# A change to a kernel

A Trainium2 kernel in raw Bass. Each change is traced through the code before it is run; then its result is given, and at the end why.

## The inputs

From the reference program:

~~~python
kernel_name = 'mk_adj_preln_d2_adj_r2_659172'
_drawn_inputs = setup_inputs
def setup_inputs(seed: int=0):
    np.random.seed(seed)
    _w = jnp.asarray
    def _rec_inputs():
        import jax
        import jax.numpy as jnp
        _gk = jax.random.key(seed)
        x = -0.0005207 + 1.001 * jax.random.normal(jax.random.fold_in(_gk, 1), (8192, 128), jnp.float32)
        _a = jax.random.bernoulli(jax.random.fold_in(_gk, 2), 0.00195312, (8192, 8192))
        _a = jnp.logical_or(_a, jnp.swapaxes(_a, -1, -2))
        _a = jnp.logical_or(_a, jnp.eye(8192, dtype=bool))
        _af = _a.astype(jnp.float32)
        adj = _af
        return (x, adj)
    x, adj = _rec_inputs()
    def _L0_gnn_setup():
        import jax, jax.numpy as jnp
        import numpy as np
        N = 4096
        D = 128
        ALPHA = 0.2
        NEG_INF = -9000000000000000.0
        key = jax.random.key(seed)
        k1, k2, k3, k4, k5, k6 = jax.random.split(key, 6)
        inputs = jax.random.normal(k1, (N, D), dtype=jnp.float32)
        adj = (jax.random.uniform(k2, (N, N)) < 32.0 / N).astype(jnp.float32)
        adj = jnp.maximum(adj, jnp.eye(N, dtype=jnp.float32))
        cmt_weight = jax.random.uniform(k3, (N, 1), dtype=jnp.float32)
        W = jax.random.normal(k4, (D, D), dtype=jnp.float32) * (1.0 / np.sqrt(D))
        a1 = jax.random.normal(k5, (D, 1), dtype=jnp.float32) * 0.1
        a2 = jax.random.normal(k6, (D, 1), dtype=jnp.float32) * 0.1
        return {'inputs': inputs, 'adj': adj, 'cmt_weight': cmt_weight, 'W': W, 'a1': a1, 'a2': a2}
    _L0_gnn_all = _L0_gnn_setup()
    _L0_gnn_in = {k: v for k, v in _L0_gnn_all.items() if k in ('cmt_weight', 'W', 'a1', 'a2')}
    del _L0_gnn_all
    def _L1_gnn_setup():
        import jax, jax.numpy as jnp
        import numpy as np
        N = 10000
        D = 128
        F = 128
        K = F // 8
        key = jax.random.key(seed)
        k1, k2, k3, k4, k5 = jax.random.split(key, 5)
        h = jax.random.normal(k1, (N, D), dtype=jnp.float32)
        adj = jax.random.uniform(k2, (N, N), dtype=jnp.float32)
        W1 = jax.random.normal(k3, (D, K), dtype=jnp.float32) * 0.05
        W2 = jax.random.normal(k4, (K, D, F), dtype=jnp.float32) * 0.05
        b = jax.random.normal(k5, (K, F), dtype=jnp.float32) * 0.05
        return {'h': h, 'adj': adj, 'W1': W1, 'W2': W2, 'b': b}
    _L1_gnn_all = _L1_gnn_setup()
    _L1_gnn_in = {k: v for k, v in _L1_gnn_all.items() if k in ('W1', 'W2', 'b')}
    del _L1_gnn_all
    return {'x': x, 'adj': adj, 'L0_gnn_cmt_weight': _L0_gnn_in['cmt_weight'], 'L0_gnn_W': _L0_gnn_in['W'], 'L0_gnn_a1': _L0_gnn_in['a1'], 'L0_gnn_a2': _L0_gnn_in['a2'], 'L1_gnn_W1': _L1_gnn_in['W1'], 'L1_gnn_W2': _L1_gnn_in['W2'], 'L1_gnn_b': _L1_gnn_in['b']}
def setup_inputs(seed=0):
    import zlib
    import numpy as np
    out = dict(_drawn_inputs(seed))
    spreads = {}
    factors = {'L0_gnn_a1': 6.427, 'L1_gnn_b': 6.357}
    for name, (base, spread) in spreads.items():
        noise = np.random.default_rng([zlib.crc32(name.encode()), seed]).standard_normal(out[name].shape)
        drawn = base * np.exp(spread * noise) if base else spread * noise
        out[name] = jnp.asarray(drawn.astype(out[name].dtype))
    for name, factor in factors.items():
        out[name] = (out[name] * factor).astype(out[name].dtype)
    return out
~~~

## The kernel

This version passes the check below. Parts that the changes do not touch are left out, as marked.

~~~python
from contextlib import ExitStack
import concourse.bass as bass
from concourse import mybir
FP32 = mybir.dt.float32
BF16 = mybir.dt.bfloat16
FP32R = mybir.dt.float32r
U8 = mybir.dt.uint8
U16 = mybir.dt.uint16
ALU = mybir.AluOpType
ACT = mybir.ActivationFunctionType
AX = mybir.AxisListType
EPS = 1e-5
SLOPE = 0.2
EDGE = 64.0
def build(nc, x, adj, W, a1, a2, W1, W2, b, out):
    N, D = x.shape
    K = W1.shape[1]
    P = 128
    T = 8
    BLK = P * T
    NB = N // BLK
    NT = NB * T
    C = T // 2
    HB = 512
    IT = NB // 2
    HT = T // 2
    assert NB == T and BLK == 2 * HB and D == P
    adj_v = adj.rearrange("(i p t) n -> i p t n", p=P, t=T)
    x_v = x.rearrange("(i p t) f -> i p t f", p=P, t=T)
    out_v = out.rearrange("(i p t) f -> i p t f", p=P, t=T)
    zrow_d = nc.dram_tensor("zrow_d", [NT, P], FP32).ap()
    maskT_d = nc.dram_tensor("maskT_d", [NB, NB, P, C * BLK], U16).ap()
    msg_d = nc.dram_tensor("msg_d", [P, NT, 2 * D], FP32R).ap()
    keep_d = nc.dram_tensor("keep_d", [P, NT, 2 * D], FP32).ap()
    credit_d = nc.dram_tensor("credit_d", [1, P], FP32).ap()
    ctx = ExitStack()
    with ctx:
        def sb(name, shape, dt=FP32):
            return ctx.enter_context(nc.sbuf_tensor(name, shape, dt))
        def bank(name):
            return ctx.enter_context(nc.psum_tensor(name, [P, HB], FP32))
        def sem(name):
            return ctx.enter_context(nc.semaphore(name))
        adj_sb = sb("adj_sb", [P, 4, HT * BLK])
        wh_mask = sb("wh_mask", [P, NT * (D + 2) + BLK * T // 2])
        mt = sb("mt", [P, 2, C, BLK], U16)
        msgs_at = nc.sbuf_base - 4 * (NT * (D + 2) + BLK * T // 2 + C * BLK)
        msgs = nc.alloc_sbuf_tensor_at("msgs", [P, NT, 2, D], FP32R, offset=msgs_at)
        mask32 = sb("mask32", [P, 2, 2, BLK], FP32R)
        p_sb = sb("p_sb", [P, 4, BLK])
        prod = sb("prod", [P, K, D])
        zb = sb("zb", [P, 2, BLK])
        ut = sb("ut", [P, T, D + 1])
        small = sb("small", [P, HB + D])
        wcat = sb("wcat", [P, K * D + K + D])
        wx_sb = sb("wx_sb", [P, D + 2])
        a12 = sb("a12", [P, 2])
        ident = sb("ident", [P, P])
        ident16 = sb("ident16", [P, P], BF16)
        zeros16 = sb("zeros16", [P, P], BF16)
        ones = sb("ones", [P, P])
        eps = sb("eps", [P, 1])
        xt = sb("xt", [P, T, D])
        keep = sb("keep", [P, 2, 2 * D])
        msg = sb("msg", [P, 2, 2 * D], FP32R)
        msg32 = sb("msg32", [P, D])
        xn = sb("xn", [P, D])
        hT = sb("hT", [P, D])
# ... lines 69 to 74 left out
        bcol = sb("bcol", [P, NT])
        qcol = sb("qcol", [P, NT])
        zcol = sb("zcol", [P, NT])
        ext = sb("ext", [P, 2])
# ... lines 79 to 86 left out
        empty = sb("empty", [P, T])
        rden = sb("rden", [P, T])
        whx = wh_mask[:, 0:NT * (D + 2)].rearrange("p (n f) -> p n f", f=D + 2)
        wh = whx[:, :, 0:D]
        fcol = whx[:, :, D:D + 2]
        w_sb = wx_sb[:, 0:D]
        wa = wx_sb[:, D:D + 2]
        m8 = wh_mask[:, NT * (D + 2):].bitcast(U8).rearrange("p (s t n) -> p s t n", s=2, t=T)
        mtb = mt[:, :, :, :].rearrange("p s c n -> p (s c n)").bitcast(U8)\
            .rearrange("p (s c n b) -> p s c n b", s=2, c=C, b=2)
        tr_sb = small[:, 0:D]
        hrep = small[:, D:2 * D]
        zT = small[0:NT, 2 * D:3 * D]
        b_sb = small[0:K, 3 * D:4 * D]
        w1T = small[0:K, HB:HB + D]
        xn8 = p_sb[:, 0:2, :].rearrange("p s (t f) -> p s t f", f=D)
        hT4 = zb[:, :, :].rearrange("p s (g n) -> p s g n", g=2)
        zdiag = prod[:, 0:T, :]
        stat8 = p_sb[:, 3, 0:NT * 6].rearrange("p (t s) -> p t s", s=6)
        mv8 = p_sb[:, 3, NT * 6:NT * 8].rearrange("p (t s) -> p t s", s=2)
        std8 = p_sb[:, 3, NT * 8:NT * 9]
        rstd8 = p_sb[:, 3, NT * 9:NT * 10]
        masks = adj_sb[:, :, :].rearrange("p s n -> p (s n)").bitcast(U8)\
            .rearrange("p (s i c n b) -> p s i c n b", s=4, i=2, c=C, b=2)
        masks_w = adj_sb[:, :, :].rearrange("p s n -> p (s n)").bitcast(U16)\
            .rearrange("p (s i w) -> p s i w", s=4, i=2)
        keeps = p_sb[:, :, :].rearrange("p s (n f) -> p (s n) f", f=2 * D)
        yT = prod[:, :, :].rearrange("p k f -> p (k f)")
        outs = zb[:, :, :].rearrange("p s (n f) -> p (s n) f", f=D)
        mt_ps = [bank("mt_ps0"), bank("mt_ps1")]
        ot_ps = [bank("ot_ps0"), bank("ot_ps1"), bank("ot_ps2")]
        hw_ps = [bank("hw_ps0"), bank("hw_ps1")]
        u_ps = ot_ps[2]
        h_ps = bank("h_ps")
        zbf = zb[:, :, :].rearrange("p s n -> p (s n)")
        acc_ps = [*mt_ps, *ot_ps[0:2]]
        y_ps = [*hw_ps, u_ps, h_ps]
        ROW = D + 1
        GROUPS = [(0, 3), (3, 6), (6, 8)]
        NODE = h_ps[:, D:D + K]
        BIAS = h_ps[:, D + K:D + K + D]
        par_in = sem("par_in")
        w2_in = sem("w2_in")
        x_in = [sem(f"x_in{i}") for i in range(NB)]
        consts = sem("consts")
        setup_pe = sem("setup_pe")
        setup_act = sem("setup_act")
# ... lines 134 to 149 left out
        adj_in = [sem(f"adj_in{q}") for q in range(4)]
        adj_cast = [sem(f"adj_cast{q}") for q in range(4)]
        turned = sem("turned")
        evicted = sem("evicted")
        mt_stored = [sem("mt_stored0"), sem("mt_stored1")]
        p_ready = sem("p_ready")
# ... lines 156 to 196 left out
        PERIOD = 7
        ORDER = (5, 0, 1, 2, 3, 4, 6, 7)
        def on_dve(first, t, ib):
            return ib == 0 or (first and t < T * PERIOD and t % PERIOD in (1, 4))
        def dve_count(first, t, ib):
            return sum(on_dve(first, v, h) for v in range(NT) for h in range(2) if (v, h) <= (t, ib))
        def act_count(first, t, ib):
            return sum(not on_dve(first, v, h) for v in range(NT) for h in range(2) if (v, h) <= (t, ib))
        first_dve = dve_count(True, NT, 0)
        first_act = act_count(True, NT, 0)
        def ends_block(jg):
            return isinstance(jg, int) and jg == IT - 1
        def attention_loop(eng, turn, start_block=None, end_block=None, alone=False):
            def one_block(ib, finish, last):
                if start_block:
                    start_block(ib, last)
                if alone or not finish:
                    turn(ib * IT, ib, 0, finish, False)
                with eng.Fori(1 if alone or not finish else 0, IT - 1) as jg:
                    turn(ib * IT + jg, ib, jg, finish, False)
                turn(ib * IT + IT - 1, ib, IT - 1, finish, last)
                if end_block:
                    end_block(ib)
# ... lines 220 to 224 left out
        def _(sp):
            def load_adj(ib, jg, p, h):
                q = 2 * p + h
                sp.dma_start(adj_sb[:, q, :].rearrange("p (t n) -> p t n", n=BLK),
                             adj_v[bass.ds(ib, 1), :, h * HT:(h + 1) * HT,
                                   bass.ds((2 * jg + p) * BLK, BLK)].rearrange("i p t n -> (i p) t n"))\
                  .then_inc(adj_in[q], 16)
# ... lines 232 to 237 left out
            def turn(i, ib, jg, finish, last):
                for p in range(2):
                    for h in range(2):
                        q = 2 * p + h
                        if not (isinstance(i, int) and i == 0 and p == 0):
                            sp.wait_ge(adj_cast[q], i)
                            load_adj(ib, jg, p, h)
            attention_loop(sp, turn)
            for q in range(4):
                sp.wait_ge(adj_cast[q], NB * IT)
            for p in range(2):
                sp.wait_ge(mt_stored[p], 16 * 2 * IT)
            def load_messages(s):
                o = ORDER[s]
                sp.dma_start(msgs[:, o * T:(o + 1) * T, :, :].rearrange("p n c f -> p (n c f)").bitcast(FP32),
                             msg_d[:, o * T:(o + 1) * T, :].rearrange("p n f -> p (n f)").bitcast(FP32))\
                  .then_inc(msgs_in[s], 16)
            def load_masks(ii, s):
# ... lines 256 to 265 left out
                sp.dma_start(masks_w[:, q, :, :],
                             maskT_d[ORDER[s], bass.ds(2 * ii, 2), :, :].rearrange("i p w -> p i w"))\
                  .then_inc(masks_in[q], 16)
            def load_kept(ii):
                sp.wait_ge(out_ready, ii * 4 + 4)
                sp.dma_start(keeps[:, :, :], keep_d[:, bass.ds(2 * T * ii, 2 * T), :]).then_inc(keeps_in, 16)
            for s in range(4):
                load_masks(0, s)
# ... lines 274 to 287 left out
                for s in range(NB):
                    load_masks(before + 1, s)
                sp.wait_ge(kept, NT + 2)
                load_kept(before + 1)
        @block.gpsimd
        def _(pool):
            pool.sem_inc(prod_read, 1)
            pool.sem_inc(kept, 1)
            pool.memset(ident[:, :], 0.0).then_inc(consts, 1)
            pool.memset(ident16[:, :], 0.0).then_inc(consts, 1)
            pool.wait_ge(consts, 2)
            for m in (ident, ident16):
                pool.affine_select(out=m[:, :], in_=m[:, :], compare_op=ALU.not_equal, fill=1.0, base=0,
                                   pattern=[[-1, P]], channel_multiplier=1).then_inc(consts, 1)
            pool.memset(zeros16[:, :], 0.0).then_inc(consts, 1)
            pool.memset(ones[:, :], 1.0).then_inc(consts, 1)
            pool.memset(eps[:, :], EPS).then_inc(consts, 1)
            pool.wait_ge(consts, 6)
            for stored in (msg_out[1], keep_out[1]):
                pool.dma_start(credit_d, ones[0:1, :]).then_inc(stored, 16)
                pool.wait_ge(stored, 16)
            def confirm(p, count):
                pool.wait_ge(msg_out[p], 16 * count)
                pool.wait_ge(keep_out[p], 16 * count)
                pool.sem_inc(kept, 1)
            def fold(m):
                for r, n in enumerate((8, 4, 2)):
                    if r:
                        pool.wait_ge(fold_step, 3 * m + r)
                    pool.tensor_tensor(prod[:, 0:n, :], prod[:, 0:n, :], prod[:, n:2 * n, :], ALU.add)\
                        .then_inc(fold_step, 1)
                pool.wait_ge(fold_step, 3 * m + 3)
                pool.tensor_tensor(msg32[:, :], prod[:, 0, :], prod[:, 1, :], ALU.add).then_inc(prod_read, 1)
            def finish_tile(p, u, m):
                confirm(1 - p, u + 1)
                for g in range(2):
                    pool.wait_ge(hw_scaled[g], 2 * m + 3)
                fold(m)
                high, low = msg[:, p, 0:D], msg[:, p, D:2 * D]
                pool.wait_ge(prod_read, m + 2)
                pool.sem_inc(past_pool, 1)
                pool.tensor_copy(high, msg32[:, :]).then_inc(cut_step, 1)
                pool.wait_ge(cut_step, 2 * m + 1)
                pool.tensor_tensor(low, msg32[:, :], high.bitcast(FP32), ALU.subtract).then_inc(cut_step, 1)
                pool.wait_ge(cut_step, 2 * m + 2)
                pool.sem_inc(past_pool, 1)
                pool.dma_start(msg_d[:, bass.ds(m, 1), :].bitcast(FP32), msg[:, p:p + 1, :].bitcast(FP32))\
                    .then_inc(msg_out[p], 16)
                pool.wait_ge(node_copied, 2 * m + 3)
                pool.wait_ge(xn_done, m + 1)
                pool.sem_inc(past_pool, 1)
                pool.dma_start(keep_d[:, bass.ds(m, 1), :], keep[:, p:p + 1, :]).then_inc(keep_out[p], 16)
            def load_z(ib):
                pool.dma_start(zbf[:, bass.ds((ib % 2) * BLK, BLK)],
                               zrow_d[bass.ds(ib * T, T), :].rearrange("t p -> (t p)").partition_broadcast(P))\
                    .then_inc(zb_in, 16)
            pool.wait_ge(z_stored, 16)
            def start_block(ib, last):
                if not last:
                    if not (isinstance(ib, int) and ib == 0):
                        pool.wait_ge(zb_in, 16 * ib)
                    pool.wait_ge(p_ready, T * NB * ib)
                    load_z(ib + 1)
            def finish_block(ib):
                with pool.Fori(0, IT) as jg:
                    for p in range(2):
                        u = ib * IT + jg
                        finish_tile(p, u, 2 * u + p)
# ... lines 356 to 386 left out
        def _(act):
            act.dma_start(w_sb[:, :], W).then_inc(par_in, 16)
            act.dma_start(a12[:, 0:1], a1).then_inc(par_in, 16)
            act.dma_start(a12[:, 1:2], a2).then_inc(par_in, 16)
            act.dma_start(b_sb[:, :], b).then_inc(par_in, 16)
            act.dma_start(wcat[:, K * D:K * D + K], W1).then_inc(par_in, 16)
            act.sem_inc(node_copied, 1)
            act.sem_inc(hw_scaled[0], 1)
            act.sem_inc(hw_scaled[1], 1)
            act.wait_ge(consts, 7)
            act.activation(std[:, :], eps[:, :], ACT.Sqrt)
            act.sem_inc(out_stored, 32)
            def deviation(i):
                act.wait_ge(mv8_done, i + 1)
                act.activation(std8[:, T * i:T * (i + 1)], mv8[:, T * i:T * (i + 1), 1], ACT.Sqrt, bias=eps[:, :])\
                   .then_inc(std8_done, 1)
            def relu_x(i):
                for g in range(2):
                    act.wait_ge(xnT_done, 2 * i + g + 1)
                    if i >= 2:
                        act.wait_ge(wh_done, 3 * (i - 2) + 2 + g)
                    act.activation(hT4[:, i % 2, g, :], mt_ps[g][:, :], ACT.Relu,
                                   accum_out=hsum[:, 2 * i + g:2 * i + g + 1]).then_inc(hT_done, 1)
            def take_wh(i):
                for g, (t0, t1) in enumerate(GROUPS):
                    act.wait_ge(wh_done, 3 * i + g + 1)
                    act.activation(whx[:, T * i + t0:T * i + t1, :].rearrange("p t f -> p (t f)"),
                                   ot_ps[g][:, 0:(t1 - t0) * (D + 2)], ACT.Copy).then_inc(wh_copied, 1)
            def cast(q, part, count, turned_before):
                act.wait_ge(adj_in[q], 16 * count)
                act.wait_ge(turned, turned_before)
                t = q % 2 * HT + part * (HT // 2)
                ins = act.activation(m8[:, q // 2, t:t + HT // 2, :].rearrange("p t n -> p (t n)"),
                                     adj_sb[:, q, part * (HT // 2) * BLK:(part + 1) * (HT // 2) * BLK], ACT.Copy,
                                     scale=EDGE)
                if part == 1:
                    ins.then_inc(adj_cast[q], 1)
            def evict(chunk, k, p, use):
                act.wait_ge(turned, chunk + 1)
                if k == 0 and not (isinstance(use, int) and use == 0):
                    act.wait_ge(p_ready, T * (2 * use + p - 1))
                    act.wait_ge(mt_stored[p], 16 * use)
                act.activation(mt[:, p, k, :], mt_ps[k % 2][:, :].bitcast(U16), ACT.Copy).then_inc(evicted, 1)
            deviation(0)
            act.wait_ge(setup_pe, 2)
            act.activation(tr_sb[:, :], u_ps[:, 0:D], ACT.Copy).then_inc(setup_act, 1)
            act.activation(w1T, u_ps[0:K, D:2 * D], ACT.Copy).then_inc(setup_act, 1)
            act.wait_ge(setup_pe, 4)
            act.activation(wa[:, :], h_ps[:, 0:2], ACT.Copy).then_inc(setup_act, 1)
            act.activation(wcat[:, K * D + K:], h_ps[:, D:2 * D], ACT.Copy).then_inc(setup_act, 1)
            deviation(1)
            relu_x(0)
# ... lines 439 to 444 left out
                if i < 5:
                    cast(i // 2, i % 2, 1, 0)
            act.activation(std[:, :], eps[:, :], ACT.Exp)
            evict(0, 0, 0, 0)
            act.wait_ge(setup_dve, 13)
            act.activation(zcol[:, :], zcol[:, :], ACT.Exp, scale=1.0 - SLOPE).then_inc(setup_act, 1)
            act.activation(qcol[:, :], fcol[:, :, 1], ACT.Exp, bias=shifts[:, 1:2], scale=SLOPE - 1.0)\
               .then_inc(setup_act, 1)
            act.activation(bcol[:, :], fcol[:, :, 1], ACT.Exp, bias=shifts[:, 0:1]).then_inc(setup_act, 1)
            for h in range(2):
                act.wait_ge(z0_done, h + 1)
                act.activation(zbf[:, h * HB:(h + 1) * HB], hw_ps[h][:, :], ACT.Copy).then_inc(z0_copied, 1)
            evict(1, 1, 0, 0)
            cast(2, 1, 1, 0)
            act.activation(std[:, :], eps[:, :], ACT.Sqrt)
            act.wait_ge(setup_pe, 8)
            act.activation(whsum[:, :], h_ps[:, 0:D], ACT.Copy).then_inc(setup_act, 1)
            act.activation(zT[:, :], h_ps[0:NT, D:D + P], ACT.Copy).then_inc(setup_act, 1)
            act.wait_ge(setup_act, 9)
            act.dma_start(zrow_d, zT[:, :]).then_inc(z_stored, 16)
            def relu_h(m):
                act.wait_ge(hps_done, m + 2)
                act.activation(hT[:, :], h_ps[:, 0:D], ACT.Relu).then_inc(h_done, 1)
            def finish_tile(k, p, u, m, t, pb, cast_ahead=None, relu_done=False):
                if k == 1:
                    act.wait_ge(mv_done, m + 2)
                    act.activation(std[:, :], mv[:, 1:2], ACT.Sqrt, bias=eps[:, :]).then_inc(std_done, 1)
                if k == 2:
                    if cast_ahead:
                        cast_ahead()
                if k == 2:
                    if not relu_done:
                        relu_h(m)
                    act.wait_ge(node_done, m + 1)
                    act.activation(node[:, :], NODE, ACT.Copy).then_inc(node_copied, 1)
                    act.wait_ge(kept, m + 1)
                    act.activation(keep[:, p, D:2 * D], BIAS, ACT.Copy).then_inc(node_copied, 1)
                    act.wait_ge(node_copied, 2 * m + 3)
                    act.wait_ge(prod_read, m + 1)
                if k >= 2:
                    for g in ((0, 1) if k == 2 else (2, 3)):
                        act.wait_ge(hw_done, 4 * m + g + 1)
                        for j in range(4):
                            head = 4 * g + j
                            ins = act.activation(prod[:, head, :], hw_ps[g % 2][:, j * D:(j + 1) * D], ACT.Copy,
                                                 scale=node[:, head:head + 1])
                        ins.then_inc(hw_scaled[g % 2], 1)
            def load_xt(pb):
                act.wait_ge(mv_done, T * pb + 1)
                act.dma_start(xt[:, :, :], x_v[bass.ds(pb, 1)].rearrange("i p t f -> (i p) t f")).then_inc(xt_in, 16)
            def copy_sums(ib):
                if not (isinstance(ib, int) and ib == 0):
                    act.wait_ge(u_read, T * ib)
                    act.wait_ge(den_read, ib)
                for h, (t0, t1) in enumerate(GROUPS):
                    if h < 2:
                        act.wait_ge(ot_done, 2 * ib + h + 1)
                    else:
                        act.wait_ge(p_used[3], 4 * IT * (ib + 1))
                    act.activation(ut[:, t0:t1, :].rearrange("p t f -> p (t f)"),
                                   ot_ps[h][:, 0:(t1 - t0) * ROW], ACT.Copy).then_inc(ot_copied, 1)
            def convert(ii, first, t):
                s, r = t // T, t % 2
                for ib in range(2):
                    if not on_dve(first, t, ib):
                        act.wait_ge(masks_in[s % 4], 16 * (ii * (NB // 4) + s // 4 + 1))
                        if not (first and t < 2):
                            act.wait_ge(conv_used[r][ib], ii * (NT // 2) + t // 2)
                        act.activation(mask32[:, r, ib, :], masks[:, s % 4, ib, t % T // 2, :, t % 2], ACT.Copy)\
                           .then_inc(conv_act, 1)
            def turn(i, ib, jg, finish, last):
                for p in range(2):
                    n = 2 * i + p
                    for k in range(C):
                        if k < 2:
                            evict(C * n + k + 2, k + 2, p, 0)
                        elif not (last and p == 1):
                            evict(C * n + k + 2, k - 2, 1 - p, i + p)
                        if k == 2:
                            act.wait_ge(evicted, C * n + C)
                            act.dma_start(maskT_d[bass.ds(2 * jg + p, 1), bass.ds(ib, 1), :, :]
                                          .rearrange("s i p w -> (s i p) w"),
                                          mt[:, p, :, :].rearrange("p c n -> p (c n)")).then_inc(mt_stored[p], 16)
                        if ends_block(jg) and p == 1 and k == 2:
                            load_xt(ib)
                        if ends_block(jg) and p == 1 and k == 3:
                            if last:
                                convert(0, True, 0)
                            copy_sums(ib)
                        ahead = None if last else lambda: cast(2 * p, 1, i + 2, C * n + C)
                        if finish:
                            u = i - IT
                            finish_tile(k, p, u, 2 * u + p, 2 * jg + p, ib - 1, ahead)
                        elif k == 2 and ahead:
                            ahead()
                        if isinstance(i, int) and i == 0 and p == 0 and k == 0:
                            for part in range(2):
                                cast(3, part, 1, 0)
                        elif k == 0:
                            if not (last and p == 1):
                                cast(3 if p == 0 else 1, 1, i + 1 + p, C * n)
                        if k == 1 and not last:
                            cast(2 * p, 0, i + 2, C * n + C)
                        if k == 2 and not last:
                            cast(2 * p + 1, 0, i + 2, C * n + C)
            attention_loop(act, turn)
            def take_bank(ii, ib):
                act.wait_ge(conv_used[1][ib], (ii + 1) * (NT // 2))
                act.wait_ge(y_turned, 4 * ii + 4)
                act.activation(yT[:, 2 * ib * HB:(2 * ib + 1) * HB], acc_ps[2 * ib][:, :], ACT.Copy, scale=1.0 / EDGE)\
                   .then_inc(y_act, 1)
            def store_out(ii, h):
                act.wait_ge(out_ready, 4 * ii + 2 * h + 6)
                act.dma_start(out_v[bass.ds(2 * ii + h, 1)].rearrange("i p t f -> (i p) t f"),
                              outs[:, h * T:(h + 1) * T, :]).then_inc(out_stored, 16)
            convert(0, True, 1)
# ... lines 561 to 588 left out
            act.wait_ge(out_stored, 16 * NB + 32)
        @block.tensor
        def _(pe):
            pe.sem_inc(hps_done, 1)
            pe.sem_inc(y_turned, 4)
            def idle_run(count):
                for _ in range(count):
                    pe.matmul(hw_ps[0][:, :], zeros16[:, :], zeros16[:, :].unsqueeze(1).to_broadcast([P, 4, P]),
                              start=True, stop=True)
            pe.wait_ge(consts, 7)
            idle_run(24)
            pe.wait_ge(par_in, 80)
            pe.transpose(u_ps[:, 0:D], w_sb[:, :], ident[:, :]).then_inc(setup_pe, 1)
            pe.transpose(u_ps[0:K, D:2 * D], wcat[:, K * D:K * D + K], ident[:, :]).then_inc(setup_pe, 1)
            pe.wait_ge(setup_act, 2)
            pe.matmul(h_ps[:, 0:2], tr_sb[:, :], a12[:, :], start=True, stop=True).then_inc(setup_pe, 1)
            pe.matmul(h_ps[:, D:2 * D], w1T, b_sb[:, :], start=True, stop=True).then_inc(setup_pe, 1)
            pe.wait_ge(setup_act, 4)
            def turn_x(i, g):
                pe.wait_ge(xn8_done, i + 1)
                if i:
                    pe.wait_ge(hT_done, 2 * (i - 1) + g + 1)
                for j in range(4):
                    ins = pe.transpose(mt_ps[g][:, j * D:(j + 1) * D], xn8[:, i % 2, 4 * g + j, :], ident[:, :])
                ins.then_inc(xnT_done, 1)
            def project(i):
                for g, (t0, t1) in enumerate(GROUPS):
                    if i:
                        pe.wait_ge(wh_copied, 3 * (i - 1) + g + 1)
                    for t in range(t0, t1):
                        pe.wait_ge(hT_done, 2 * i + t // 4 + 1)
                        ins = pe.matmul(ot_ps[g][:, (t - t0) * (D + 2):(t - t0 + 1) * (D + 2)],
                                        hT4[:, i % 2, t // 4, t % 4 * P:(t % 4 + 1) * P], wx_sb[:, :], start=True, stop=True)
                        if t == t1 - 1:
                            ins.then_inc(wh_done, 1)
# ... lines 624 to 626 left out
            idle_run(4)
            for i in range(NB):
                if i + 1 < NB:
                    for g in range(2):
                        turn_x(i + 1, g)
                project(i)
                if i < NB - 1:
                    idle_run(4)
            def turn_mask(chunk, k, p, casts):
                if k == 0:
                    for h in range(2):
                        pe.wait_ge(adj_cast[2 * p + h], casts)
                if not (isinstance(chunk, int) and chunk < 2):
                    pe.wait_ge(evicted, chunk - 1)
                words = mt_ps[k % 2][:, :].bitcast(BF16)
                for t in range(T):
                    ins = pe.transpose(words[:, t * P:(t + 1) * P],
                                       m8[:, p, t, :].bitcast(BF16)[:, k:BLK // 2:C], ident16[:, :])
                ins.then_inc(turned, 1)
            pe.wait_ge(hT_done, 2 * NB)
            turn_mask(0, 0, 0, 1)
            turn_mask(1, 1, 0, 1)
            pe.wait_ge(setup_dve, 4)
            pe.transpose(h_ps[0:2, 0:P], ext[:, :], ident[:, :]).then_inc(setup_pe, 1)
            pe.wait_ge(setup_dve, 6)
            pe.matmul(h_ps[:, HB // 2:HB // 2 + 2], ones[0:2, :], extd[:, :], start=True, stop=True)\
              .then_inc(setup_pe, 1)
            idle_run(4)
            for h in range(2):
                pe.wait_ge(diag_done, h + 1)
                pe.matmul(hw_ps[h][:, :], ones[:, :], zdiag[:, 4 * h:4 * h + 4, :].rearrange("p t f -> p (t f)"),
                          start=True, stop=True).then_inc(z0_done, 1)
            pe.wait_ge(setup_dve, 13)
            pe.matmul(h_ps[:, 0:D], hrep[:, :], w_sb[:, :], start=True, stop=True).then_inc(setup_pe, 1)
            pe.transpose(h_ps[0:NT, D:D + P], zcol[:, :], ident[:, :]).then_inc(setup_pe, 1)
            def finish_tile(k, m, pb):
                if k == 2:
                    pe.wait_ge(h_done, m + 1)
                    pe.matmul(h_ps[:, D:D + K + D], hT[:, :], wcat[:, K * D:], start=True, stop=True)\
                      .then_inc(node_done, 1)
                if k >= 2:
                    for g in ((0, 1) if k == 2 else (2, 3)):
                        pe.wait_ge(hw_scaled[g % 2], 2 * m + g // 2 + 1)
                        pe.matmul(hw_ps[g % 2][:, :], hT[:, :], wcat[:, g * HB:(g + 1) * HB], start=True, stop=True)\
                          .then_inc(hw_done, 1)
            def finish_turn_h(m):
                pe.wait_ge(xn_done, m + 1)
                pe.wait_ge(node_copied, 2 * m + 1)
                pe.transpose(h_ps[:, 0:D], xn[:, :], ident[:, :]).then_inc(hps_done, 1)
            pe.wait_ge(w2_in, 16)
            def half_turn(ib, jg, p, finish, last):
                i = ib * IT + jg
                n = 2 * i + p
                m = 2 * (i - IT) + p
                if not finish:
                    pe.wait_ge(wh_scaled, n + 2)
                    pe.sem_inc(past_pe, 1)
                for k in range(C):
                    if k < 2:
                        turn_mask(C * n + k + 2, k + 2, p, 0)
                    elif not (last and p == 1):
                        turn_mask(C * n + k + 2, k - 2, 1 - p, i + 1 + p)
                    for b_ in range(2):
                        r = 2 * (k % 2) + b_
                        pe.wait_ge(p_ready, 2 * (C * n + k) + b_ + 1)
                        begin = isinstance(jg, int) and jg == 0 and p == 0 and k == 0 and b_ == 0
                        end = ends_block(jg) and p == 1 and k == C - 1 and b_ == 1
                        rows = whx[:, bass.ds((2 * jg + p) * T + 2 * k + b_, 1), 0:ROW].rearrange("p t f -> p (t f)")
                        for h, (t0, t1) in enumerate(GROUPS):
                            if begin and finish:
                                pe.sem_inc(past_pe, 1)
# ... lines 698 to 704 left out
                        ins.then_inc(p_used[r], 1)
                        if finish and k == 2 and b_ == 0:
                            finish_turn_h(m)
                    if finish:
                        finish_tile(k, m, ib - 1)
            def blocks(ib, finish, last):
                half_turn(ib, 0, 0, finish, False)
                with pe.Fori(0, IT - 1) as jg:
                    half_turn(ib, jg, 1, finish, False)
                    half_turn(ib, jg + 1, 0, finish, False)
                half_turn(ib, IT - 1, 1, finish, last)
# ... lines 716 to 719 left out
            def turn_result(ii):
                pe.wait_ge(y_act, 2 * ii + 2)
                pe.wait_ge(y_dve, 2 * ii + 2)
                pe.wait_ge(out_ready, 4 * ii + 4)
                for g in range(4):
                    for j in range(4):
                        ins = pe.transpose(y_ps[g][:, j * P:(j + 1) * P],
                                           yT[:, (4 * g + j) * P:(4 * g + j + 1) * P], ident[:, :])
                    ins.then_inc(y_turned, 1)
            def gather(ii, first):
                for t in range(NT):
# ... lines 731 to 735 left out
                    for ib in range(2):
# ... lines 737 to 750 left out
                        for c in range(2):
                            for h in range(2):
                                ins = pe.matmul(acc_ps[2 * ib + h][:, :], msgs[:, ORDER[s] * T + t % T, c, :],
                                                mask32[:, r, ib, h * HB:(h + 1) * HB],
                                                start=t == 0 and c == 0, stop=t == NT - 1 and c == 1)
                        ins.then_inc(conv_used[r][ib], 1)
# ... lines 757 to 765 left out
                    if t == 1 and not first:
                        turn_result(ii - 1)
            pe.wait_ge(evicted, C * NB * NB)
            gather(0, True)
            with pe.Fori(1, NB // 2) as ii:
# ... lines 771 to 773 left out
        def _(dve):
            dve.sem_inc(mv_done, 1)
            dve.sem_inc(out_ready, 4)
            def statistics(i):
                dve.wait_ge(x_in[i], 16)
                for n in range(T * i, T * (i + 1)):
                    ins = dve.bn_stats(stat8[:, n, :], wh[:, n, :])
                ins.then_inc(stats8, 1)
                dve.wait_ge(stats8, i + 1)
                for n in range(T * i, T * (i + 1)):
                    ins = dve.bn_aggr(mv8[:, n, :], stat8[:, n, :])
                ins.then_inc(mv8_done, 1)
            def norm(i):
                dve.wait_ge(std8_done, i + 1)
                dve.reciprocal(rstd8[:, T * i:T * (i + 1)], std8[:, T * i:T * (i + 1)]).then_inc(rstd8_done, 1)
                dve.wait_ge(rstd8_done, i + 1)
                if i >= 2:
                    dve.wait_ge(xnT_done, 2 * (i - 1))
                for t in range(T):
                    n = T * i + t
                    ins = dve.tensor_scalar(xn8[:, i % 2, t, :], wh[:, n, :], mv8[:, n, 0:1], rstd8[:, n:n + 1],
                                            ALU.subtract, ALU.mult)
                ins.then_inc(xn8_done, 1)
# ... lines 797 to 809 left out
            dve.wait_ge(setup_dve, 5)
            dve.tensor_scalar(extd[:, :], ident[0:2, 0:2], ext2[:, 0:1], None, ALU.mult).then_inc(setup_dve, 1)
            dve.wait_ge(setup_pe, 6)
            dve.tensor_copy(gmm[:, :], h_ps[:, HB // 2:HB // 2 + 2]).then_inc(setup_dve, 1)
# ... lines 814 to 823 left out
            for h in range(2):
                dve.tensor_tensor(zdiag[:, 4 * h:4 * h + 4, :], ident[:, :].unsqueeze(1).to_broadcast([P, 4, P]),
                                  zcol[:, 4 * h:4 * h + 4].unsqueeze(2).to_broadcast([P, 4, P]), ALU.mult)\
                   .then_inc(diag_done, 1)
            def scale_rows(n):
                rows = wh[:, bass.ds(n * T, T), :]
                dve.tensor_tensor(rows, rows, bcol[:, bass.ds(n * T, T)].unsqueeze(2).to_broadcast([P, T, D]),
                                  ALU.mult).then_inc(wh_scaled, 1)
            dve.wait_ge(setup_act, 7)
            dve.tensor_copy(whx[:, :, D], bcol[:, :]).then_inc(wh_scaled, 1)
            scale_rows(0)
            def finish_tile(k, p, u, m, t, pb):
                x1 = keep[:, p, 0:D]
                if k == 0:
                    dve.wait_ge(den_read, pb + 1)
                    dve.scalar_tensor_tensor(att[:, :], whsum[:, :], empty[:, bass.ds(t, 1)],
                                             ut[:, bass.ds(t, 1), 0:D].rearrange("p t f -> p (t f)"),
                                             ALU.mult, ALU.add).then_inc(u_read, 1)
                elif k == 1:
                    dve.wait_ge(u_read, m + 1)
                    dve.tensor_scalar(att[:, :], att[:, :], rden[:, bass.ds(t, 1)], 0.0, ALU.mult, ALU.max)\
                       .then_inc(x1_step, 1)
                    dve.wait_ge(x1_step, 3 * m + 1)
                    dve.wait_ge(xt_in, 16 * (pb + 1))
                    dve.wait_ge(kept, m + 1)
                    dve.tensor_tensor(x1, att[:, :], xt[:, bass.ds(t, 1), :].rearrange("p t f -> p (t f)"), ALU.add)\
                       .then_inc(x1_step, 1)
                    dve.wait_ge(x1_step, 3 * m + 2)
                    dve.bn_stats(stat[:, :], x1).then_inc(x1_step, 1)
                    dve.wait_ge(x1_step, 3 * m + 3)
                    dve.sem_inc(past_dve, 1)
                    dve.bn_aggr(mv[:, :], stat[:, :]).then_inc(mv_done, 1)
                elif k == 2:
                    dve.wait_ge(std_done, m + 1)
                    dve.reciprocal(rstd[:, :], std[:, :]).then_inc(rstd_done, 1)
                    dve.wait_ge(rstd_done, m + 1)
                    dve.wait_ge(hps_done, m + 1)
                    dve.tensor_scalar(xn[:, :], x1, mv[:, 0:1], rstd[:, :], ALU.subtract, ALU.mult)\
                       .then_inc(xn_done, 1)
            def weigh(n, i, ib, p, k, b_, tile):
                r = 2 * (k % 2) + b_
                dve.wait_ge(p_used[r], 4 * i + 2 * p + k // 2)
                dve.scalar_tensor_tensor(p_sb[:, r, :], zbf[:, bass.ds((ib % 2) * BLK, BLK)],
                                         qcol[:, bass.ds(tile + b_, 1)], mtb[:, p, k, :, b_],
                                         ALU.max, ALU.mult).then_inc(p_ready, 1)
            def turn(i, ib, jg, finish, last):
                for p in range(2):
                    n = 2 * i + p
                    u = i - IT
                    for k in range(C):
                        c = C * n + k
                        tile = (2 * jg + p) * T + 2 * k
                        dve.wait_ge(evicted, c + 1)
                        weighed = p == 0 and k == 0 and isinstance(jg, int) and jg == 0
                        if not weighed:
                            weigh(n, i, ib, p, k, 0, tile)
                        if finish and k < 3:
                            finish_tile(k, p, u, 2 * u + p, 2 * jg + p, ib - 1)
                        if not weighed:
                            weigh(n, i, ib, p, k, 1, tile)
                        if not finish and k == 1 and not (ends_block(jg) and p == 1):
                            scale_rows(n + 1)
            def start_weights(ib):
                if isinstance(ib, int) and ib == 0:
                    dve.wait_ge(z0_copied, 2)
                else:
                    dve.wait_ge(zb_in, 16 * ib)
                dve.wait_ge(evicted, C * NB * ib + 1)
                for b_ in range(2):
                    weigh(NB * ib, IT * ib, ib, 0, 0, b_, 0)
            def convert(ii, first, t):
                s, r = t // T, t % 2
                for ib in range(2):
                    if on_dve(first, t, ib):
                        dve.wait_ge(masks_in[s % 4], 16 * (ii * (NB // 4) + s // 4 + 1))
                        if not (first and t < 2):
                            dve.wait_ge(conv_used[r][ib], ii * (NT // 2) + t // 2)
                        dve.tensor_copy(mask32[:, r, ib, :], masks[:, s % 4, ib, t % T // 2, :, t % 2])\
                           .then_inc(conv_dve, 1)
            def end_block(ib):
                if not (isinstance(ib, int) and ib == NB - 1):
                    start_weights(ib + 1)
                else:
                    for t in range(2):
                        convert(0, True, t)
                dve.wait_ge(ot_copied, 3 * ib + 3)
                dve.tensor_scalar(empty[:, :], ut[:, :, D], 0.0, None, ALU.is_equal).then_inc(den_step, 1)
                dve.wait_ge(den_step, 2 * ib + 1)
                dve.scalar_tensor_tensor(den[:, :], empty[:, :], float(N), ut[:, :, D], ALU.mult, ALU.add)\
                   .then_inc(den_step, 1)
                dve.wait_ge(den_step, 2 * ib + 2)
                dve.reciprocal(rden[:, :], den[:, :]).then_inc(den_read, 1)
            start_weights(0)
            attention_loop(dve, turn, None, end_block, alone=True)
            def take_bank(ii, ib):
                h = 2 * ib + 1
                dve.wait_ge(conv_used[1][ib], (ii + 1) * (NT // 2))
                dve.wait_ge(y_turned, 4 * ii + 4)
                dve.tensor_scalar(yT[:, h * HB:(h + 1) * HB], acc_ps[h][:, :], 1.0 / EDGE, None, ALU.mult)\
                   .then_inc(y_dve, 1)
# ... lines 924 to 934 left out
            def finish_last(mi, steps):
                for k in steps:
                    finish_tile(k, mi % 2, (NB - 1) * IT + mi // 2, (NB - 1) * T + mi, mi, NB - 1)
# ... lines 938 to 961 left out
_INS = ["x", "adj", "L0_gnn_W", "L0_gnn_a1", "L0_gnn_a2", "L1_gnn_W1", "L1_gnn_W2", "L1_gnn_b"]
def kernel(**inputs):
# ... lines 964 to 968 left out
    for name in _INS:
        a = _np.ascontiguousarray(inputs[name])
        arrays[f"in_{name}_dram"] = a
        args.append(nc.dram_tensor(f"in_{name}_dram", a.shape, mybir.dt.from_np(a.dtype), kind="ExternalInput").ap())
    shape = inputs["x"].shape
    args.append(nc.dram_tensor("out_0_dram", shape, FP32, kind="ExternalOutput").ap())
# ... lines 975 to 978 left out
~~~

## The check

Each version is built for the chip and then run in the instruction-level simulator with its race detector on. The run must end, and the outputs must be finite and agree with the reference within bounds. A version can fail by a data race, a semaphore race, a deadlock, NaN or inf, wrong values, a read of memory that it has not written, or a refusal by the build. The simulator fills memory that was never written with NaN and refuses most reads of bytes that still belong to an earlier tile.

## Change 1, to the kernel above

~~~diff
--- before.py
+++ after.py
@@ -45,6 +45,8 @@
         wh_mask = sb("wh_mask", [P, NT * (D + 2) + BLK * T // 2])
         mt = sb("mt", [P, 2, C, BLK], U16)
         msgs_at = nc.sbuf_base - 4 * (NT * (D + 2) + BLK * T // 2 + C * BLK)
+        m8_at = nc.sbuf_base - 4 * (BLK * T // 2 + C * BLK)
+        m8_words = nc.alloc_sbuf_tensor_at("m8_words", [P, 2, T, BLK // 4], FP32, offset=m8_at)
         msgs = nc.alloc_sbuf_tensor_at("msgs", [P, NT, 2, D], FP32R, offset=msgs_at)
         mask32 = sb("mask32", [P, 2, 2, BLK], FP32R)
         p_sb = sb("p_sb", [P, 4, BLK])
@@ -56,7 +58,6 @@
         wx_sb = sb("wx_sb", [P, D + 2])
         a12 = sb("a12", [P, 2])
         ident = sb("ident", [P, P])
-        ident16 = sb("ident16", [P, P], BF16)
         zeros16 = sb("zeros16", [P, P], BF16)
         ones = sb("ones", [P, P])
         eps = sb("eps", [P, 1])
@@ -93,7 +94,7 @@
         wa = wx_sb[:, D:D + 2]
         m8 = wh_mask[:, NT * (D + 2):].bitcast(U8).rearrange("p (s t n) -> p s t n", s=2, t=T)
         mtb = mt[:, :, :, :].rearrange("p s c n -> p (s c n)").bitcast(U8)\
-            .rearrange("p (s c n b) -> p s c n b", s=2, c=C, b=2)
+            .rearrange("p (s c n b) -> p s c n b", s=2, c=2, b=4)
         tr_sb = small[:, 0:D]
         hrep = small[:, D:2 * D]
         zT = small[0:NT, 2 * D:3 * D]
@@ -107,7 +108,7 @@
         std8 = p_sb[:, 3, NT * 8:NT * 9]
         rstd8 = p_sb[:, 3, NT * 9:NT * 10]
         masks = adj_sb[:, :, :].rearrange("p s n -> p (s n)").bitcast(U8)\
-            .rearrange("p (s i c n b) -> p s i c n b", s=4, i=2, c=C, b=2)
+            .rearrange("p (s i c n b) -> p s i c n b", s=4, i=2, c=2, b=4)
         masks_w = adj_sb[:, :, :].rearrange("p s n -> p (s n)").bitcast(U16)\
             .rearrange("p (s i w) -> p s i w", s=4, i=2)
         keeps = p_sb[:, :, :].rearrange("p s (n f) -> p (s n) f", f=2 * D)
@@ -294,15 +295,13 @@
             pool.sem_inc(prod_read, 1)
             pool.sem_inc(kept, 1)
             pool.memset(ident[:, :], 0.0).then_inc(consts, 1)
-            pool.memset(ident16[:, :], 0.0).then_inc(consts, 1)
-            pool.wait_ge(consts, 2)
-            for m in (ident, ident16):
-                pool.affine_select(out=m[:, :], in_=m[:, :], compare_op=ALU.not_equal, fill=1.0, base=0,
-                                   pattern=[[-1, P]], channel_multiplier=1).then_inc(consts, 1)
+            pool.wait_ge(consts, 1)
+            pool.affine_select(out=ident[:, :], in_=ident[:, :], compare_op=ALU.not_equal, fill=1.0, base=0,
+                               pattern=[[-1, P]], channel_multiplier=1).then_inc(consts, 1)
             pool.memset(zeros16[:, :], 0.0).then_inc(consts, 1)
             pool.memset(ones[:, :], 1.0).then_inc(consts, 1)
             pool.memset(eps[:, :], EPS).then_inc(consts, 1)
-            pool.wait_ge(consts, 6)
+            pool.wait_ge(consts, 5)
             for stored in (msg_out[1], keep_out[1]):
                 pool.dma_start(credit_d, ones[0:1, :]).then_inc(stored, 16)
                 pool.wait_ge(stored, 16)
@@ -451,10 +450,10 @@
             act.activation(qcol[:, :], fcol[:, :, 1], ACT.Exp, bias=shifts[:, 1:2], scale=SLOPE - 1.0)\
                .then_inc(setup_act, 1)
             act.activation(bcol[:, :], fcol[:, :, 1], ACT.Exp, bias=shifts[:, 0:1]).then_inc(setup_act, 1)
+            evict(1, 1, 0, 0)
             for h in range(2):
                 act.wait_ge(z0_done, h + 1)
                 act.activation(zbf[:, h * HB:(h + 1) * HB], hw_ps[h][:, :], ACT.Copy).then_inc(z0_copied, 1)
-            evict(1, 1, 0, 0)
             cast(2, 1, 1, 0)
             act.activation(std[:, :], eps[:, :], ACT.Sqrt)
             act.wait_ge(setup_pe, 8)
@@ -462,6 +461,7 @@
             act.activation(zT[:, :], h_ps[0:NT, D:D + P], ACT.Copy).then_inc(setup_act, 1)
             act.wait_ge(setup_act, 9)
             act.dma_start(zrow_d, zT[:, :]).then_inc(z_stored, 16)
+            evict(2, 2, 0, 0)
             def relu_h(m):
                 act.wait_ge(hps_done, m + 2)
                 act.activation(hT[:, :], h_ps[:, 0:D], ACT.Relu).then_inc(h_done, 1)
@@ -510,16 +510,16 @@
                         act.wait_ge(masks_in[s % 4], 16 * (ii * (NB // 4) + s // 4 + 1))
                         if not (first and t < 2):
                             act.wait_ge(conv_used[r][ib], ii * (NT // 2) + t // 2)
-                        act.activation(mask32[:, r, ib, :], masks[:, s % 4, ib, t % T // 2, :, t % 2], ACT.Copy)\
+                        act.activation(mask32[:, r, ib, :], masks[:, s % 4, ib, t % T // 4, :, t % 4], ACT.Copy)\
                            .then_inc(conv_act, 1)
             def turn(i, ib, jg, finish, last):
                 for p in range(2):
                     n = 2 * i + p
                     for k in range(C):
-                        if k < 2:
-                            evict(C * n + k + 2, k + 2, p, 0)
+                        if k == 0:
+                            evict(C * n + 3, 3, p, 0)
                         elif not (last and p == 1):
-                            evict(C * n + k + 2, k - 2, 1 - p, i + p)
+                            evict(C * n + k + 3, k - 1, 1 - p, i + p)
                         if k == 2:
                             act.wait_ge(evicted, C * n + C)
                             act.dma_start(maskT_d[bass.ds(2 * jg + p, 1), bass.ds(ib, 1), :, :]
@@ -633,15 +633,14 @@
                 if i < NB - 1:
                     idle_run(4)
             def turn_mask(chunk, k, p, casts):
-                if k == 0:
-                    for h in range(2):
-                        pe.wait_ge(adj_cast[2 * p + h], casts)
+                if k < 2:
+                    pe.wait_ge(adj_cast[2 * p + k], casts)
                 if not (isinstance(chunk, int) and chunk < 2):
                     pe.wait_ge(evicted, chunk - 1)
-                words = mt_ps[k % 2][:, :].bitcast(BF16)
-                for t in range(T):
+                words = mt_ps[k % 2][:, :]
+                for t in range(HT):
                     ins = pe.transpose(words[:, t * P:(t + 1) * P],
-                                       m8[:, p, t, :].bitcast(BF16)[:, k:BLK // 2:C], ident16[:, :])
+                                       m8_words[:, p, k % 2 * HT + t, k // 2:BLK // 4:2], ident[:, :])
                 ins.then_inc(turned, 1)
             pe.wait_ge(hT_done, 2 * NB)
             turn_mask(0, 0, 0, 1)
@@ -659,6 +658,7 @@
             pe.wait_ge(setup_dve, 13)
             pe.matmul(h_ps[:, 0:D], hrep[:, :], w_sb[:, :], start=True, stop=True).then_inc(setup_pe, 1)
             pe.transpose(h_ps[0:NT, D:D + P], zcol[:, :], ident[:, :]).then_inc(setup_pe, 1)
+            turn_mask(2, 2, 0, 1)
             def finish_tile(k, m, pb):
                 if k == 2:
                     pe.wait_ge(h_done, m + 1)
@@ -682,10 +682,10 @@
                     pe.wait_ge(wh_scaled, n + 2)
                     pe.sem_inc(past_pe, 1)
                 for k in range(C):
-                    if k < 2:
-                        turn_mask(C * n + k + 2, k + 2, p, 0)
+                    if k == 0:
+                        turn_mask(C * n + 3, 3, p, 0)
                     elif not (last and p == 1):
-                        turn_mask(C * n + k + 2, k - 2, 1 - p, i + 1 + p)
+                        turn_mask(C * n + k + 3, k - 1, 1 - p, i + 1 + p)
                     for b_ in range(2):
                         r = 2 * (k % 2) + b_
                         pe.wait_ge(p_ready, 2 * (C * n + k) + b_ + 1)
@@ -864,16 +864,15 @@
                 r = 2 * (k % 2) + b_
                 dve.wait_ge(p_used[r], 4 * i + 2 * p + k // 2)
                 dve.scalar_tensor_tensor(p_sb[:, r, :], zbf[:, bass.ds((ib % 2) * BLK, BLK)],
-                                         qcol[:, bass.ds(tile + b_, 1)], mtb[:, p, k, :, b_],
+                                         qcol[:, bass.ds(tile + b_, 1)], mtb[:, p, k // 2, :, 2 * (k % 2) + b_],
                                          ALU.max, ALU.mult).then_inc(p_ready, 1)
             def turn(i, ib, jg, finish, last):
                 for p in range(2):
                     n = 2 * i + p
                     u = i - IT
                     for k in range(C):
-                        c = C * n + k
                         tile = (2 * jg + p) * T + 2 * k
-                        dve.wait_ge(evicted, c + 1)
+                        dve.wait_ge(evicted, C * n + 2 * (k // 2) + 2)
                         weighed = p == 0 and k == 0 and isinstance(jg, int) and jg == 0
                         if not weighed:
                             weigh(n, i, ib, p, k, 0, tile)
@@ -888,7 +887,7 @@
                     dve.wait_ge(z0_copied, 2)
                 else:
                     dve.wait_ge(zb_in, 16 * ib)
-                dve.wait_ge(evicted, C * NB * ib + 1)
+                dve.wait_ge(evicted, C * NB * ib + 2)
                 for b_ in range(2):
                     weigh(NB * ib, IT * ib, ib, 0, 0, b_, 0)
             def convert(ii, first, t):
@@ -898,7 +897,7 @@
                         dve.wait_ge(masks_in[s % 4], 16 * (ii * (NB // 4) + s // 4 + 1))
                         if not (first and t < 2):
                             dve.wait_ge(conv_used[r][ib], ii * (NT // 2) + t // 2)
-                        dve.tensor_copy(mask32[:, r, ib, :], masks[:, s % 4, ib, t % T // 2, :, t % 2])\
+                        dve.tensor_copy(mask32[:, r, ib, :], masks[:, s % 4, ib, t % T // 4, :, t % 4])\
                            .then_inc(conv_dve, 1)
             def end_block(ib):
                 if not (isinstance(ib, int) and ib == NB - 1):
~~~

### Trace

1. The diff, hunk by hunk.
   - Adds `m8_at` and `m8_words`, an FP32 view [P,2,8,256] placed by offset over the tail of `wh_mask`.
   - Drops the `ident16` buffer (256 bytes per partition).
   - `mtb` is regrouped from c=4, b=2 to c=2, b=4.
   - `masks` is regrouped the same way.
   - Pool setup: the memset and `affine_select` of `ident16` go; the `consts` waits become 1 (was 2) and 5 (was 6).
   - ACT setup: `evict(1, 1, 0, 0)` moves ahead of the z0 copies; `evict(2, 2, 0, 0)` is added after the zrow store.
   - ACT `convert` uses indices `t % T // 4` and `t % 4`.
   - ACT `turn` evicts three chunks ahead.
   - PE `turn_mask`: four FP32 transposes by `ident`, one `adj_cast` wait for k<2.
   - PE setup: `turn_mask(2, 2, 0, 1)` is added.
   - PE `half_turn`: chunks run three ahead.
   - DVE: `weigh` index, `evicted` thresholds in `turn` and `start_weights`, and `convert` index.

2. Address of `m8_words`. `wh_mask` ends in BLK*T//2 = 4096 words and `mt` takes 2*4*1024*2 = 16384 bytes = 4*C*BLK. `nc.sbuf_base` is read just after `mt`, so `m8_at` lies 4*(4096+4096) bytes below it, at the start of the m8 part. The shape 2*8*256 = 4096 words fills it exactly. The bytes come from `cast` through `m8`. Row t of slot s is 1024 bytes under both names, so the two agree.

3. Does the regrouped layout keep the node of each byte? The word taken is k//2 + 2j, so its bytes are 8j + 4*(k//2) + b, with b from 0 to 3. That is tile 4*(k//2)+b on partition j. Chunk k carries rows t = k%2*4 .. +3, hence 512 words, one 2 KiB bank. In `mtb`, c=k//2 spans two chunks, 1024 words. `weigh` for k=3, b_=1 reads c=1, byte 3, tile 7 = 2*3+1. `convert` at t=6 reads c=1, byte 2, tile 6. The layout closes, and 65536 bytes / (4*2*2*4) = 1024 for `masks`.

4. Is an FP32 transpose legal and bit preserving? The Trainium skill says a TensorE transpose writes its input dtype uncast to PSUM; `ident` is FP32 and so is the bank. The words hold bytes 0x00 or 0x40, so none is a NaN pattern. Some are subnormal, and the skill does not say how a transpose treats subnormal fp32. That point stays a small doubt, reached only in the mask phase.

5. Bank reuse. `turn_mask` waits `evicted >= chunk - 1`, which is the eviction of chunk-2, the previous tenant of bank k%2. ACT's `evict` waits `turned >= chunk + 1`. Chunk 2 needs evicted 1, and chunk 3 needs evicted 2. The alternation is ordered both ways.

6. Cast waits. For k=0 the rows are 0..3, cast by q=2p; for k=1 they are 4..7, cast by q=2p+1. Chunk 1 needs adj_cast[1] >= 1, which the setup casts i=2,3 supply. At n=0, chunk 4 needs adj_cast[2] >= 1, from `cast(2, 1, 1, 0)`; chunk 5 needs adj_cast[3] >= 1, from the two parts issued at turn 0, k=0, ahead of ACT's eviction of chunk 5. At i=5, p=1, chunk C*11+5 needs adj_cast[1] >= 7, issued as cast(1,1,7) at that turn's k=0. Overwriting: cast(2p,0,i+2) waits turned C*n+4, past chunk k=3. These close.

7. Slot reuse of `mt`. At turn k=1, `evict(C*n+4, 0, 1-p, i+p)` waits p_ready T*(2*use+slot-1). For i=5, p=0 that is slot 1, use 5, so 8*10 = 80: DVE has finished n=9, the last reader of slot 1. The mt_stored wait of 16*5 covers stores issued at earlier turns' k=2. For i=5, p=1 it is slot 0, use 6: 8*11 = 88, that is n=10. At the last n=63, k=0 evicts chunk 255 and later k evict nothing, so the total is 256 = C*NB*NB.

8. DVE thresholds. `evicted >= C*n + 2*(k//2) + 2` gives +2 for k=0,1 and +4 for k=2,3, matching the two half chunks. `start_weights(1)` needs 32*1+2 = 34, reached by chunk 33, evicted at n=7, k=2 (28+5). ACT gets there without needing the next block's weights. No cycle.

9. Setup order of evictions. ACT's `evict(1)` needs turned 2, and PE's `turn_mask(1)` comes before its setup_dve waits. `evict(2)` needs turned 3; PE issues chunk 2 after the transpose that makes setup_pe 8, on which ACT waited before. This also closes.

10. Removed Pool instructions and the semaphore they raised. The old increments of `consts` were: memset ident 1, memset ident16 2, two selects 3 and 4, zeros16 5, ones 6, eps 7. Total 7. The new ones are: memset ident 1, select 2, zeros16 3, ones 4, eps 5. Total 5. Pool's own wait, now 5, is met.

11. Who else waits on `consts`? ACT has `act.wait_ge(consts, 7)` before `act.activation(std[:, :], eps[:, :], ACT.Sqrt)`. PE has `pe.wait_ge(consts, 7)` before `idle_run(24)`. Neither line occurs in any hunk, so both still ask for 7. Does another increment reach it? Every printed `.then_inc(consts, 1)` is in the Pool setup, and the old count of seven matches the constant 7 exactly. The left-out lines show no other hunk, and the passing count needs none. The semaphore therefore stops at 5.

12. Consequence by hand. ACT starts its five parameter DMAs, raises its credits and halts at consts 7. It never runs `deviation(0)`, so std8_done stays 0 and DVE stops in `norm`. PE raises its credits and halts before the first matmul. Pool passes its credit DMAs and stops at `pool.wait_ge(z_stored, 16)`, whose store ACT would have issued. SP can start its first loads but then needs `adj_cast`, which ACT raises. Nothing can raise `consts` further. This holds on every schedule.

13. Weighing. The layout, bank reuse, casts and slots close; the subnormal transpose is a doubt never reached. The stall on `consts` comes before any transpose and is certain from the printed lines, so the forecast is a hang early in setup with ACT and PE waiting for 7 against 5.

Verdict before the run: it deadlocks (chance of passing: 3 in 100).

### Result

The version deadlocked.

~~~text
DeadlockException: Deadlock detected!
simulate(): machine quiescent with 53 timeline(s) still parked — deadlock:
  core 0 I-2681: parked on SemWait { wait: SyncWait { sync_type: semaphore, id: 110, ant_name: Some("consts"), wait_mode: sem_ge_imm, wait_value: Some(7), wait_reg: None }, receive_overhead_ns: 29 }
  core 0 I-2698: parked on DeviceAcq
~~~

## Trying a fix

Step 11 found this fault: the parked `consts` wait for 7, semaphore id 110, is one of the two waits it names, against the total of 5 in step 10. The excerpt names no engine for I-2681. Both waits must ask for 5.

~~~diff
--- before.py
+++ after.py
@@ -393,5 +393,5 @@
             act.sem_inc(hw_scaled[0], 1)
             act.sem_inc(hw_scaled[1], 1)
-            act.wait_ge(consts, 7)
+            act.wait_ge(consts, 5)
             act.activation(std[:, :], eps[:, :], ACT.Sqrt)
             act.sem_inc(out_stored, 32)
@@ -596,5 +596,5 @@
                     pe.matmul(hw_ps[0][:, :], zeros16[:, :], zeros16[:, :].unsqueeze(1).to_broadcast([P, 4, P]),
                               start=True, stop=True)
-            pe.wait_ge(consts, 7)
+            pe.wait_ge(consts, 5)
             idle_run(24)
             pe.wait_ge(par_in, 80)
~~~

Five is the whole new total, so both waits still cover `ident`, `zeros16`, `ones` and `eps`. The transposes, evictions and casts three chunks ahead run for the first time; their counts close, and the old BF16 transposes already carried subnormal patterns such as 0x0040. What remains is a `consts` wait in a left-out line, or a refusal of the aliased FP32 view. Neither looks likely, so a pass is expected. Chance of passing: 85 in 100.

The patched version passed the check.

The pass confirms that five increments satisfy both waits and that the deadlock is gone; it also admits the longer lead of mask chunks and the FP32 transpose in the simulator, though the patched version was not run on a chip. Only the transposes and the evictions run three chunks ahead; the change leaves the lines of the casts as they were. The patch cures the fault: the waits still cover every Pool constant, so no order is added and no part of the change is given up. The printed code shows no further place to mend.

## Why change 1 failed

The rule comes from the code: a `wait_ge` passes only if the increments of its semaphore reach its threshold. Before change 1 the increments of the two `ident16` instructions were among the seven that both waits needed.

A chip would hang as well (not run): the Trainium skill's page on debugging hangs lists unsatisfiable semaphore waits as a usual cause.

The trace in hindsight. The trace's forecast of a deadlock was right, and steps 10 and 11 decided it.

One detail of step 12 is false: ACT "raises its credits and halts at consts 7". Only three of its four printed credits come before the wait, `node_copied` and the two `hw_scaled`; `act.sem_inc(out_stored, 32)` follows it. The deadlock does not depend on it.

The patched version passed, so the simulator accepts the regrouped layout and the FP32 transpose of mask words. The doubt of step 4 about subnormal words stays open on a chip, since the patched version has that transpose too.

To carry over. When a change removes instructions that increment a counting semaphore, recount the total and compare it with every wait on that semaphore on every engine, not only the waits the diff touches.
